# A change to a kernel

A Trainium2 kernel in raw Bass. Each change is traced through the code before it is run; then its result is given, and at the end why.

## The inputs

From the reference program:

~~~python
kernel_name = 'mk_audio_tower_d2_tok_audfeat2048_r4_244dca'
~~~

The reference program's inputs, by name, type and shape:

~~~text
x: float32 [64, 375, 1]
L0_tok_W: float32 [512, 128]
L0_tok_b: float32 [512]
L0_attn_Wq: float32 [512, 512]
L0_attn_Wk: float32 [512, 512]
L0_attn_Wv: float32 [512, 512]
L0_attn_Wp: float32 [512, 512]
L0_ffn_router_w: float32 [512, 16]
L0_ffn_gate_w: float32 [16, 512, 192]
L0_ffn_up_w: float32 [16, 512, 192]
L0_ffn_down_w: float32 [16, 192, 512]
L1_attn_Wq: float32 [512, 512]
L1_attn_Wk: float32 [512, 128]
L1_attn_Wv: float32 [512, 128]
L1_attn_Wo: float32 [512, 512]
L1_ffn_SU_ug: float32 [512]
L1_ffn_SU_dp: float32 [2048]
L1_ffn_Wscale_ug: float32 [4096]
L1_ffn_Wscale_dp: float32 [512]
L1_ffn_W_up: float32 [2048, 512]
L1_ffn_W_gate: float32 [2048, 512]
L1_ffn_W_down: float32 [512, 2048]
~~~

## The kernel

This version passes the check below. Parts that the changes do not touch are left out, as marked.

~~~python
from contextlib import ExitStack
import concourse.bass as bass
from concourse import mybir
F32, F32R, BF16 = mybir.dt.float32, mybir.dt.float32r, mybir.dt.bfloat16
ALU = mybir.AluOpType
ACT = mybir.ActivationFunctionType
AX = mybir.AxisListType.X
P = 128
TILES = 2
TOK = TILES * P
T = 4
C = 512
KC = C // P
H, D = 16, 32
KV = 4
GRP = H // KV
# ... lines 17 to 22 stand in the diff
FC = I // P
FCH = KC * 2 * P
# ... lines 25 to 27 left out
K_ID, K_H, K_REP, K_MASK, K_MNEG, K_REV = 0, 128, 256, 768, 832, 896
K_COLS = 912
class Order:
    def __init__(self, eng, sem):
        self.eng, self.sem, self.n, self.of = eng, sem, 0, [0] * TILES
    def mark(self, ins, tile=None):
        ins.then_inc(self.sem, 1)
        self.n += 1
        self.of = [self.n if tile in (None, t) else n for t, n in enumerate(self.of)]
    def settle(self, tile=None):
        self.eng.wait_ge(self.sem, self.n if tile is None else self.of[tile])
def tower(nc, patches, tok_w, tok_b, att_w, router, moe_gu, moe_dn, l1_w, vec_cols, ws_dp, ffn_w,
          down_w, consts, out):
    with ExitStack() as ctx:
        def sb(name, shape, dt=F32, scope=ctx):
            return scope.enter_context(nc.sbuf_tensor(f"s_{name}", shape, dt))
        def sem(name):
            return ctx.enter_context(nc.semaphore(name))
        bank = [ctx.enter_context(nc.psum_tensor(f"bank{i}", [P, 512], F32)) for i in range(8)]
# ... lines 47 to 52 left out
        with ExitStack() as tail_scope:
            w1_hi = sb("w1_hi", [P, KC, QKV1], F32R, tail_scope)
            w1_lo = sb("w1_lo", [P, KC, QKV1], F32R, tail_scope)
# ... lines 56 to 63 left out
        bias = sb("bias", [P, C])
        wsdp = sb("wsdp", [P, C])
        con = sb("con", [P, K_COLS])
        ident = con[:, K_ID:K_ID + P]
# ... lines 68 to 71 left out
        xt_hi = sb("xt_hi", [P, KC, TOK], F32R)
        xt_lo = sb("xt_lo", [P, KC, TOK], F32R)
        ident_b = sb("ident_b", [P, P], BF16)
        had = sb("had", [P, P], F32R)
        ident_r = sb("ident_r", [E, E], F32R)
        rw_hi = sb("rw_hi", [P, KC, E], F32R)
        rw_lo = sb("rw_lo", [P, KC, E], F32R)
        cols = sb("cols", [P, KC + 3 * FC])
        su_c = cols[:, 0:KC]
        sudp_c, wsu_c, wsg_c = (cols[:, KC + n * FC:KC + (n + 1) * FC] for n in range(3))
# ... lines 82 to 88 stand in the diff
        onesf = sb("onesf", [P, P])
        ld_in, ld_bias, ld_con, ld_small = sem("ld_in"), sem("ld_bias"), sem("ld_con"), sem("ld_small")
        ld_att = [sem(f"ld_att{m}") for m in range(4)]
        ld_gu = [sem(f"ld_gu{s}") for s in range(4)]
        ld_dn = [sem(f"ld_dn{s}") for s in range(2)]
# ... lines 94 to 100 stand in the diff
        sides_ready = sem("sides_ready")
        abs_done, tot_done, tern_ready = sem("abs_done"), sem("tot_done"), sem("tern_ready")
        qx_ready, qxt_done, qxt_ready, qkv0_done = sem("qx_ready"), sem("qxt_done"), sem("qxt_ready"), sem("qkv0_done")
        kvq_ready, scl_done, krep_done, krep_used = sem("kvq_ready"), sem("scl_done"), sem("krep_done"), sem("krep_used")
# ... lines 105 to 115 stand in the diff
        rep1_done = sem("rep1_done")
        hads_ready, xf_done, xfh_ready, xf_ready = sem("hads_ready"), sem("xf_done"), sem("xfh_ready"), sem("xf_ready")
        fwh_ready, fw_ready, fg_done, fu_done = sem("fwh_ready"), sem("fw_ready"), sem("fg_done"), sem("fu_done")
# ... lines 119 to 124 left out
        o1h_ready, o1_ready = sem("o1h_ready"), sem("o1_ready")
        XT_BANK = (1, 1, 1, 2, 1)
        WARM, GAP, FILL = (18, 24, 18), 20, 7
        LAST_REP = (2 * T - 1, 1)
# ... lines 129 to 136 stand in the diff
                A["tern_p"] = sb("tern_p", [P, KC, C], F32R, s2)
                A["sign"] = [sb(f"sign{j}", [P, KC, C], BF16, s2) for j in range(2)]
# ... lines 139 to 141 left out
                A["half"] = sb("half", [P, 4], F32, s2)
# ... lines 143 to 154 left out
                A["sh"] = sb("sh0", [P, 6, TILES, H], F32, s2)
# ... lines 156 to 168 stand in the diff
            L["o_hi"] = sb("o1_hi", [P, KC, C], F32R, s)
            L["o_lo"] = sb("o1_lo", [P, KC, C], F32R, s)
            L["xn"] = sb("xn2", [P, TILES, C], F32, s)
            L["q"] = sb("q1", [P, TILES, C], F32, s)
            L["kv"] = sb("kv1", [P, TILES, 2 * KV * D], F32, s)
# ... lines 174 to 176 left out
            M["w_hi"] = [sb(f"f_hi{j}", [P, KC, 2 * P], F32R, s) for j in range(2)]
            M["w_lo"] = [sb(f"f_lo{j}", [P, KC, 2 * P], F32R, s) for j in range(2)]
            M["hads"] = sb("hads", [P, 2, KC, P], F32R, s)
        with ExitStack() as s:
            M["silu"] = [sb(f"fs{j}", [P, TOK], F32, s) for j in range(2)]
            M["h"] = [sb(f"fh{j}", [P, TOK], F32, s) for j in range(2)]
            M["h_hi"] = [sb(f"fhh{j}", [P, TOK], F32R, s) for j in range(4)]
# ... lines 184 to 194 left out
        down_raw = big_raw[:, :].rearrange("p (f n) -> p f n", f=FC)
        qkv1_raw = l1_raw[:, 0:KC * QKV1].rearrange("p (k n) -> p k n", k=KC)
        o1_raw = l1_raw[:, KC * QKV1:].rearrange("p (k n) -> p k n", k=KC)
        def moe_gu_raw(e):
            return moe_raw[:, e % 4 * KC * GU:(e % 4 + 1) * KC * GU].rearrange("p (k n) -> p k n", k=KC)
        def moe_dn_raw(p):
            at = 4 * KC * GU + p % 2 * 3 * C
# ... lines 202 to 211 stand in the diff
            return ap[:].rearrange("p (a b) n -> p a b n", a=2)[:, :, i]
# ... lines 213 to 223 left out
        def over_d(ap):
            return ap.unsqueeze(2).to_broadcast([P, H, D])
        def over_s(ap):
            return ap.unsqueeze(2).to_broadcast([P, TILES, T, H])
# ... lines 228 to 233 stand in the diff
        def _(sp):
            sp.dma_start(A["patches"][:], patches).then_inc(ld_in, 16)
            sp.dma_start(A["tok_w"][:], tok_w).then_inc(ld_in, 16)
            sp.dma_start(bias[:], tok_b.to_broadcast([P, C])).then_inc(ld_bias, 16)
            sp.dma_start(con[:], consts).then_inc(ld_con, 16)
            for m in range(4):
                sp.dma_start(big_raw[:, m * KC * C:(m + 1) * KC * C], att_w[m]).then_inc(ld_att[m], 16)
            sp.dma_start(cols[:], vec_cols).then_inc(ld_small, 16)
            sp.dma_start(wsdp[:], ws_dp.to_broadcast([P, C])).then_inc(ld_small, 16)
            sp.dma_start(router_raw[:], router).then_inc(ld_small, 16)
            for e in range(2):
                sp.dma_start(moe_gu_raw(e), moe_gu[e]).then_inc(ld_gu[e], 16)
            sp.dma_start(moe_dn_raw(0), moe_dn[0]).then_inc(ld_dn[0], 16)
            for e in range(2, 4):
                sp.dma_start(moe_gu_raw(e), moe_gu[e]).then_inc(ld_gu[e], 16)
            sp.dma_start(moe_dn_raw(1), moe_dn[1]).then_inc(ld_dn[1], 16)
            sp.dma_start(l1_raw[:], l1_w).then_inc(ld_l1, 16)
            sp.wait_ge(tern_ready, 4)
            sp.dma_start(big_raw[:], down_w).then_inc(ld_down, 16)
# ... lines 253 to 262 stand in the diff
                    sp.wait_ge(qkv1_done, 2 * TILES)
                sp.dma_start(ffn_raw[:, 4 * g * FCH:4 * (g + 1) * FCH], ffn_w[g]).then_inc(ld_ffn[g], 16)
            for t in range(TILES):
                sp.wait_ge(out_ready, t + 1)
                sp.dma_start(out[t], h[:, t, :]).then_inc(stored, 16)
# ... lines 268 to 274 stand in the diff
                    pool.tensor_tensor(rstd[:, t:t + 1], vare[:, t:t + 1], neg_half[:], ALU.pow).then_inc(rstd_ready, 1)
# ... lines 276 to 278 left out
            pool.tensor_copy(ident_b[:], ident).then_inc(con_ready, 1)
            pool.tensor_copy(A["rep_b"][:], rep_f).then_inc(con_ready, 1)
            pool.tensor_copy(ident_r[:], ident[0:E, 0:E]).then_inc(con_ready, 1)
# ... lines 282 to 321 stand in the diff
            for k in range(KC):
# ... lines 323 to 334 stand in the diff
            junk = Order(act, act_ord)
            def abs_sums(m):
# ... lines 337 to 342 left out
                act.sem_inc(abs_done, 1)
# ... lines 344 to 347 left out
            def exp(n, src, dst):
                act.wait_ge(arg_ready, n + 1)
                act.activation(dst, src, ACT.Exp).then_inc(exp_done, 1)
            def xt_high(n):
                t = n % TILES
# ... lines 353 to 363 stand in the diff
                    act.wait_ge(tern_ready, m - 1)
                act.activation(A["sign"][m % 2][:], att_raw[m], ACT.Sign, bias=A["half"][:, m:m + 1]
# ... lines 366 to 368 left out
            sign(0)
            for t in range(TILES):
                copy_qxt(t)
# ... lines 372 to 379 stand in the diff
            act.wait_ge(tern_ready, 3)
            for j, scale in enumerate((-1.0, 1.0)):
                junk.mark(act.activation(A["sign"][j][:], att_raw[3], ACT.Sign, bias=A["half"][:, 3:4], scale=scale))
# ... lines 383 to 385 left out
            act.sem_inc(sides_ready, 1)
# ... lines 387 to 389 left out
            def dn_high(p):
                act.wait_ge(ld_dn[p % 2], 16 * (p // 2 + 1))
# ... lines 392 to 452 stand in the diff
            xt_high(9)
            for n in range(2):
                act.wait_ge(xf_done, n + 1)
                act.activation(M["xf_hi"][:, 2 * n:2 * n + 2, :], tb(n, 2)[:].rearrange("p (k n) -> p k n", k=2),
                               ACT.Copy, scale=float(C) ** -0.5).then_inc(xfh_ready, 1)
            def wd_high(c):
                if c == 0:
                    act.wait_ge(fold_done, 1)
                if c >= 4:
                    act.wait_ge(down_done, c - 3)
                act.copy(wd_hi[:, c % 4, :], down_raw[:, c, :]).then_inc(wdh_ready, 1)
# ... lines 464 to 495 left out
        def _(pe):
            def transposes(n, src, t):
                pe.wait_ge(xn_ready, n + 1)
                for k in range(KC):
                    last = pe.transpose(tb(t, XT_BANK[n // 2])[:, k * P:(k + 1) * P], src[:, t, k * P:(k + 1) * P], ident)
                last.then_inc(xnt_done, 1)
            def split_products(dst, x, w_hi, w_lo, first=True, last=True):
                x_hi, x_lo = x
                pe.matmul(dst, x_hi, w_hi, start=first, stop=False)
                pe.matmul(dst, x_hi, w_lo, start=False, stop=False)
                return pe.matmul(dst, x_lo, w_hi, start=False, stop=last)
            def xt(k, t):
                return xt_hi[:, k, t * P:(t + 1) * P], xt_lo[:, k, t * P:(t + 1) * P]
# ... lines 509 to 524 left out
            for t in range(TILES):
                pe.wait_ge(qx_ready, t + 1)
                ps = tb(t, 1)[:].bitcast(BF16)
                for k in range(KC):
                    last = pe.transpose(ps[:, k * P:(k + 1) * P], A["qx"][:, t, k * P:(k + 1) * P], ident_b[:])
# ... lines 530 to 532 left out
            for m in range(3):
                pe.wait_ge(tern_ready, m + 1)
                for t in range(TILES):
                    for k in range(KC):
                        last = pe.matmul(tb(t, (0, 2, 3)[m])[:], A["qxt"][:, t, k, :], tern[m][:, k, :],
# ... lines 538 to 541 left out
            for t in range(TILES):
                for s in range(T):
                    at = (t * T + s) * 2 * H
                    last = pe.matmul(bank[1][:, at:at + 2 * H], rep_f[:, s, :], A["g3"][:, t, 1:3, :], start=True, stop=True)
# ... lines 546 to 562 left out
            for t in range(TILES):
                transposes(t, A["xn"], t)
                keep_warm(bank[3], FILL)
                pe.wait_ge(tern_ready, 4)
                pe.wait_ge(xt_ready, t + 1)
                for k in range(KC):
                    x_hi, x_lo = xt(k, t)
                    pe.matmul(tb(t, 0)[:], x_hi, A["tern_p"][:, k, :], start=(k == 0), stop=False)
                    last = pe.matmul(tb(t, 0)[:], x_lo, A["tern_p"][:, k, :], start=False, stop=(k == KC - 1))
                last.then_inc(proj_done, 1)
                if t == 0:
                    keep_warm(bank[3], GAP)
            transposes(2, B["xn"], 0)
            keep_warm(bank[3], GAP)
            transposes(3, B["xn"], 1)
# ... lines 578 to 642 stand in the diff
            keep_warm(bank[3], FILL)
            pe.wait_ge(w1_ready, KC)
            for t in range(TILES):
                pe.wait_ge(xt_ready, 5 + t)
                for dst, a, b in ((tb(t, 3)[:, 0:QKV1 - C], C, QKV1), (tb(t, 2)[:], 0, C)):
                    for k in range(KC):
                        last = split_products(dst, xt(k, t), w1_hi[:, k, a:b], w1_lo[:, k, a:b], k == 0, k == KC - 1)
                    last.then_inc(qkv1_done, 1)
                pe.wait_ge(kv1_ready, t + 1)
# ... lines 652 to 657 left out
            pe.wait_ge(o1_ready, 1)
            for t in range(TILES):
                pe.wait_ge(xt_ready, 7 + t)
                for k in range(KC):
                    last = split_products(tb(t, 3)[:], xt(k, t), L["o_hi"][:, k, :], L["o_lo"][:, k, :],
# ... lines 663 to 672 left out
            for i in range(KC):
                dst = tb(i // 2, 2)[:, i % 2 * TOK:(i % 2 + 1) * TOK]
                for k in range(KC):
                    sign = bin(i & k).count("1") % 2
                    pe.matmul(dst, M["hads"][:, sign, k, :], xt_hi[:, k, :], start=(k == 0), stop=False)
                    last = pe.matmul(dst, M["hads"][:, sign, k, :], xt_lo[:, k, :], start=False, stop=(k == KC - 1))
# ... lines 679 to 681 left out
            def ffn_gu(f):
# ... lines 683 to 687 left out
                for n, done in ((0, fg_done), (1, fu_done)):
                    dst = tb(j, n)[:, 0:TOK]
# ... lines 690 to 728 left out
        def _(dve):
# ... lines 730 to 755 left out
                dve.tensor_scalar(A["half"][:, a:b], sw, 0.5, None, ALU.mult).then_inc(half_ready, 1)
# ... lines 757 to 784 left out
                dve.scalar_tensor_tensor(tern[m][:], att_raw[m], A["half"][:, m:m + 1], A["sign"][m % 2][:],
                                         ALU.is_gt, ALU.min).then_inc(tern_ready, 1)
# ... lines 787 to 916 left out
            for t in range(TILES):
# ... lines 918 to 936 left out
                dve.scalar_tensor_tensor(h[:, t, :], z[:, t, :], m[:, 3], h[:, t, :], ALU.mult, ALU.add
                                         ).then_inc(h_ready0, 1)
                dve.wait_ge(h_ready0, t + 1)
                moments(t)
# ... lines 941 to 954 stand in the diff
            rev2 = rev.unsqueeze(1).to_broadcast([P, TILES, E])
            dve.wait_ge(router_done, 1)
            scores = bank[4][:, 0:TILES * E].rearrange("p (t e) -> p t e", t=TILES)
            o.mark(dve.tensor_reduce(tops[:, 0, :], scores, AX, ALU.max))
            o.settle()
            dve.tensor_tensor(top[:, 0], scores, over_e(tops[:, 0, :]), ALU.subtract).then_inc(arg_ready, 1)
            dve.wait_ge(exp_done, 2)
            prob = top[:, 1]
            def pick(cand, n):
# ... lines 964 to 972 left out
                o.settle()
# ... lines 974 to 979 stand in the diff
            o.settle()
            o.mark(dve.reciprocal(tops[:, 5, :], tops[:, 4, :]))
# ... lines 982 to 1014 stand in the diff
                    dve.sem_inc(pe_wake, 1)
                else:
                    dve.wait_ge(dn_done, PAIRS)
                o.mark(dve.tensor_tensor(h[:, t, :], tb(t, 0)[:], h[:, t, :], ALU.add), t)
                moments(t)
            for t in range(TILES):
# ... lines 1021 to 1026 stand in the diff
                at = s % 2 * 256 + part * KV * D
                return tb(t, s // 2)[:, at:at + KV * D].rearrange("p (g d) -> p g d", g=KV) \
                    .unsqueeze(2).to_broadcast([P, KV, GRP, D])
# ... lines 1030 to 1032 left out
            for t in range(TILES):
                dve.wait_ge(q1_ready, t + 1)
# ... lines 1035 to 1045 left out
            for t in range(TILES):
                for s in range(T):
                    w = sc[:, 0, t, s, :].rearrange("p (g r) -> p g r", g=KV).unsqueeze(3).to_broadcast([P, KV, GRP, D])
                    o.mark(dve.tensor_tensor(grouped(prod[:, t, s, :]), rep(t, s, 1), w, ALU.mult), t)
                    if t == 0 and s == 0:
                        o.settle(t)
                        dve.sem_inc(pe_wake, 1)
# ... lines 1053 to 1058 stand in the diff
                o.mark(dve.tensor_tensor(h[:, t, :], tb(t, 3)[:], h[:, t, :], ALU.add), t)
                moments(t)
# ... lines 1061 to 1068 left out
            for n in range(2):
                dve.wait_ge(xfh_ready, n + 1)
# ... lines 1071 to 1081 stand in the diff
                odd = tb(1, 3)[:].rearrange("p (i n) -> p i n", i=2)
                o.mark(dve.tensor_tensor(half_rotated[:, 0:2], M["a"][:], odd, ALU.add))
                dve.tensor_tensor(half_rotated[:, 2:4], M["a"][:], odd, ALU.subtract).then_inc(hd_read, 1)
# ... lines 1085 to 1092 left out
            def u_low(g):
                for i in range(2):
                    dve.wait_ge(u_hi, 2 * g + i + 1)
                    dve.tensor_tensor(half_of(M["u_lo"][g % 2], i), half_of(M["u"], i),
                                      half_of(M["u_hi"][g % 2], i).bitcast(F32), ALU.subtract).then_inc(u_ready, 1)
# ... lines 1098 to 1161 left out
    gate, up, down = a["L0_ffn_gate_w"], a["L0_ffn_up_w"], a["L0_ffn_down_w"]
# ... lines 1163 to 1176 left out
    gate, up = (chunked(a[f"L1_ffn_{n}"].T).reshape(P, KC, FC, P) for n in ("W_gate", "W_up"))
# ... lines 1178 to 1188 left out
~~~

## The check

Each version is built for the chip and then run in the instruction-level simulator with its race detector on. The run must end, and the outputs must be finite and agree with the reference within bounds. A version can fail by a data race, a semaphore race, a deadlock, NaN or inf, wrong values, a read of memory that it has not written, or a refusal by the build. The simulator fills memory that was never written with NaN and refuses most reads of bytes that still belong to an earlier tile. The race detector takes semaphore waits and drains, with what follows from them, as order. Queue order serves between TensorE's matmuls and transposes, except in the row-tile case below; on another engine it does not order a compute instruction's write after an earlier compute instruction's read, whatever the distance. It also counts as data races, when nothing orders them, two engines on one PSUM bank and 32-partition quadrant, reads included; two matmuls from different row tiles of one tiling mode into one bank and quadrant; and two Pool instructions in which different Q7 cores both read or both write the same 16 partitions, the cores being counted from each operand's start partition. A wait on an engine's compute instruction covers its earlier compute instructions. Most reads of SBUF or PSUM bytes last written under another tensor's name are refused, padding included.

## Change 1, to the kernel above

~~~diff
--- before.py
+++ after.py
@@ -17,6 +17,9 @@
 QKV1 = C + 2 * KV * D
 E, F = 16, 192
 GU = 2 * F
+MAIN = 2 * P
+REST = GU - MAIN
+UNITS = 3 * E // 2
 PAIRS = E // 2
 MOE_F32 = 4 * KC * GU + 2 * 3 * C
 I = 2048
@@ -82,7 +85,6 @@
         stats = sb("stats", [P, TILES, 6])
         mv = sb("mv", [P, TILES, 2])
         vare = sb("vare", [P, TILES])
-        fold = bias
         rstd = sb("rstd", [P, TILES])
         router_raw = sb("router_raw", [P, KC, E])
         neg_half = sb("neg_half", [P, 1])
@@ -94,7 +96,7 @@
         ld_l1, ld_down = sem("ld_l1"), sem("ld_down")
         ld_ffn = [sem(f"ld_ffn{g}") for g in range(4)]
         stored = sem("stored")
-        dve_ord, act_ord, pool_ord = sem("dve_ord"), sem("act_ord"), sem("pool_ord")
+        dve_ord, act_ord = sem("dve_ord"), sem("act_ord")
         con_ready, pool_con = sem("con_ready"), sem("pool_con")
         emb_done, var_ready, rstd_ready = sem("emb_done"), sem("var_ready"), sem("rstd_ready")
         half_ready, sign_done = sem("half_ready"), sem("sign_done")
@@ -105,11 +107,13 @@
         arg_ready, exp_done = sem("arg_ready"), sem("exp_done")
         xn_ready, xnt_done, xt_hi_ready, xt_ready = sem("xn_ready"), sem("xnt_done"), sem("xt_hi_ready"), sem("xt_ready")
         proj_done = sem("proj_done")
-        rw_ready, router_t_done, st_copied = sem("rw_ready"), sem("router_t_done"), sem("st_copied")
+        rw_ready, sel_ready = sem("rw_ready"), sem("sel_ready")
         router_done, comb_ready, combt_done = sem("router_done"), sem("comb_ready"), sem("combt_done")
         cth_ready, ct_ready = sem("cth_ready"), sem("ct_ready")
         guh_ready, gu_ready, dnh_ready, dn_ready = sem("guh_ready"), sem("gu_ready"), sem("dnh_ready"), sem("dn_ready")
-        gu_part, cb_done, dn_done, fold_done = sem("gu_part"), sem("cb_done"), sem("dn_done"), sem("fold_done")
+        resth_ready, rest_ready = sem("resth_ready"), sem("rest_ready")
+        gate_done, up_done, cb_done = sem("gate_done"), sem("up_done"), sem("cb_done")
+        dn_done, fold_done = sem("dn_done"), sem("fold_done")
         silu_done, mul_done, h_raw, h_hi, h_ready = sem("silu_done"), sem("mul_done"), sem("h_raw"), sem("h_hi"), sem("h_ready")
         w1h_ready, w1_ready = sem("w1h_ready"), sem("w1_ready")
         qkv1_done, q1_ready, kv1_ready = sem("qkv1_done"), sem("q1_ready"), sem("kv1_ready")
@@ -129,8 +133,10 @@
         HALF_AT = (1, 1, 2, 3)
         A, B, L, M = {}, {}, {}, {}
         with ExitStack() as s:
-            B["gu_hi"] = [sb(f"gu_hi{j}", [P, KC, GU], F32R, s) for j in range(2)]
-            B["gu_lo"] = [sb(f"gu_lo{j}", [P, KC, GU], F32R, s) for j in range(2)]
+            B["gu_hi"] = [sb(f"gu_hi{j}", [P, KC, MAIN], F32R, s) for j in range(2)]
+            B["gu_lo"] = [sb(f"gu_lo{j}", [P, KC, MAIN], F32R, s) for j in range(2)]
+            B["rest_hi"] = sb("rest_hi", [P, KC, 2, 2, REST // 2], F32R, s)
+            B["rest_lo"] = sb("rest_lo", [P, KC, 2, 2, REST // 2], F32R, s)
             with ExitStack() as s2:
                 A["patches"] = sb("patches", [P, TOK], F32, s2)
                 A["tok_w"] = sb("tok_w", [P, C], F32, s2)
@@ -156,13 +162,14 @@
             with ExitStack() as s2:
                 B["dn_hi"] = sb("dn_hi", [P, 3, C], F32R, s2)
                 B["dn_lo"] = sb("dn_lo", [P, 3, C], F32R, s2)
-                B["silu"] = [sb(f"silu{j}", [P, 2, TOK], F32, s2) for j in range(2)]
-                B["hm"] = [sb(f"hm{j}", [P, 2, TOK], F32, s2) for j in range(2)]
+                B["silu"] = [sb(f"silu{j}", [P, TOK], F32, s2) for j in range(2)]
+                B["hm"] = [sb(f"hm{j}", [P, TOK], F32, s2) for j in range(4)]
+                B["sel"] = sb("sel", [E, E, P // 2], F32R, s2)
+                B["fold"] = sb("fold", [P, 2, C], F32, s2)
                 B["ht_hi"] = [sb(f"ht_hi{j}", [P, 3, TOK], F32R, s2) for j in range(2)]
                 B["ht_lo"] = [sb(f"ht_lo{j}", [P, 3, TOK], F32R, s2) for j in range(2)]
                 B["top"] = sb("top", [P, 8, TILES, E], F32, s2)
                 B["tops"] = sb("tops", [P, 6, TILES], F32, s2)
-                B["scores_t"] = sb("scores_t", [E, TOK], F32, s2)
                 B["ct_hi"] = sb("ct_hi", [E, TOK], F32R, s2)
                 B["ct_lo"] = sb("ct_lo", [E, TOK], F32R, s2)
         with ExitStack() as s:
@@ -202,10 +209,15 @@
             return moe_raw[:, at:at + 3 * C].rearrange("p (k n) -> p k n", k=3)
         def ffn_chunk_raw(f):
             return ffn_raw[:, f * FCH:(f + 1) * FCH].rearrange("p (k n) -> p k n", k=KC)
-        def rest_half(e):
-            return slice(64 * (e % 2), 64 * (e % 2) + 64)
-        def gate_half(e):
-            return slice(64 - 64 * (e % 2), 128 - 64 * (e % 2))
+        def main_of(e):
+            return moe_gu_raw(e)[:, :, 0:MAIN]
+        def rest_of(e, up):
+            at = MAIN + (REST // 2 if up == e % 2 else 0)
+            return moe_gu_raw(e)[:, :, at:at + REST // 2]
+        def rest_part(name, e, up):
+            return B[name][:, :, up, e % 2, :]
+        def unit_of(e):
+            return 3 * (e // 2) + e % 2
         def rep_count(n, t):
             return TILES * n + t + 1 if n < T else TILES * T + T * t + n - T + 1
         def every_other(ap, i):
@@ -228,6 +240,13 @@
         block = ctx.enter_context(nc.Block())
         def tb(t, n):
             return bank[4 * t + n]
+        def gate_bank(n):
+            return bank[(1, 2, 3)[n % 3]]
+        def up_bank(n):
+            return bank[(5, 6, 7)[n % 3]]
+        def cb_of(n):
+            return (bank[0][:, 0:TOK], bank[0][:, TOK:2 * TOK], bank[4][:, 0:TOK])[n] if n < 3 \
+                else up_bank(n)[:, TOK:2 * TOK]
         def rep_bank(n, t):
             return bank[2] if (n, t) == LAST_REP else tb(t, (0, 2, 3)[n % 3])
         @block.sync
@@ -253,10 +272,12 @@
             for p in range(2, PAIRS):
                 for e in (2 * p, 2 * p + 1):
                     sp.wait_ge(gu_ready, e - 3)
+                    sp.wait_ge(rest_ready, p - 1)
                     sp.dma_start(moe_gu_raw(e), moe_gu[e]).then_inc(ld_gu[e % 4], 16)
                 sp.wait_ge(dn_ready, p - 1)
                 sp.dma_start(moe_dn_raw(p), moe_dn[p]).then_inc(ld_dn[p % 2], 16)
             sp.wait_ge(gu_ready, E)
+            sp.wait_ge(rest_ready, PAIRS)
             sp.wait_ge(dn_ready, PAIRS)
             for g in range(4):
                 if g == 2:
@@ -268,7 +289,6 @@
             sp.wait_ge(stored, 16 * TILES)
         @block.gpsimd
         def _(pool):
-            o = Order(pool, pool_ord)
             def rsqrt(n):
                 for t in range(TILES):
                     pool.wait_ge(var_ready, TILES * n + t + 1)
@@ -282,40 +302,17 @@
             pool.tensor_copy(had[:], con[:, K_H:K_H + P]).then_inc(con_ready, 1)
             pool.wait_ge(pool_con, 1)
             rsqrt(0)
+            pool.wait_ge(sides_ready, 1)
+            pool.wait_ge(tern_ready, 3)
+            pool.wait_ge(kvq_ready, 5)
+            pool.tensor_tensor(A["tern_p"][:], A["sign"][0][:], A["sign"][1][:], ALU.subtract).then_inc(tern_ready, 1)
             for e in range(2):
                 pool.wait_ge(guh_ready, e + 1)
-                pool.tensor_tensor(B["gu_lo"][e][:], moe_gu_raw(e), B["gu_hi"][e][:].bitcast(F32), ALU.subtract
+                pool.tensor_tensor(B["gu_lo"][e][:], main_of(e), B["gu_hi"][e][:].bitcast(F32), ALU.subtract
                                    ).then_inc(gu_ready, 1)
-            pool.wait_ge(sides_ready, 1)
-            pool.wait_ge(tern_ready, 3)
-            pool.tensor_tensor(A["tern_p"][:], A["sign"][0][:], A["sign"][1][:], ALU.subtract).then_inc(tern_ready, 1)
             pool.wait_ge(rw_hi_ready, 1)
             pool.tensor_tensor(rw_lo[:], router_raw[:], rw_hi[:].bitcast(F32), ALU.subtract).then_inc(rw_ready, 1)
             rsqrt(1)
-            pool.wait_ge(ld_down, 16)
-            for lo in range(4):
-                s0, s1, s2, s3 = (down_raw[:, lo + 4 * i, :] for i in range(4))
-                f = fold[:]
-                o.settle()
-                o.mark(pool.tensor_tensor(f, s0, s2, ALU.add))
-                o.mark(pool.tensor_tensor(s2, s0, s2, ALU.subtract))
-                o.settle()
-                o.mark(pool.tensor_tensor(s0, s1, s3, ALU.add))
-                o.mark(pool.tensor_tensor(s3, s1, s3, ALU.subtract))
-                o.settle()
-                o.mark(pool.tensor_tensor(s1, f, s0, ALU.subtract))
-                o.mark(pool.tensor_tensor(s0, f, s0, ALU.add))
-                o.settle()
-                o.mark(pool.tensor_tensor(f, s2, s3, ALU.add))
-                o.mark(pool.tensor_tensor(s3, s2, s3, ALU.subtract))
-                o.settle()
-                o.mark(pool.tensor_copy(s2, f))
-            o.settle()
-            pool.sem_inc(fold_done, 1)
-            for k in range(KC):
-                pool.wait_ge(w1h_ready, k + 1)
-                pool.tensor_tensor(w1_lo[:, k, :], qkv1_raw[:, k, :], w1_hi[:, k, :].bitcast(F32), ALU.subtract
-                                   ).then_inc(w1_ready, 1)
             rsqrt(2)
             pool.wait_ge(ld_small, 48)
             pool.wait_ge(dn_done, PAIRS)
@@ -323,12 +320,6 @@
                 for n, sign in enumerate((1.0, -1.0)):
                     pool.tensor_scalar(M["hads"][:, n, k, :], con[:, K_H:K_H + P], su_c[:, k:k + 1], sign,
                                        ALU.mult, ALU.mult).then_inc(hads_ready, 1)
-            pool.wait_ge(o1h_ready, 1)
-            pool.tensor_tensor(L["o_lo"][:], o1_raw, L["o_hi"][:].bitcast(F32), ALU.subtract).then_inc(o1_ready, 1)
-            for f in range(2):
-                pool.wait_ge(fwh_ready, f + 1)
-                pool.tensor_tensor(M["w_lo"][f][:], ffn_chunk_raw(f), M["w_hi"][f][:].bitcast(F32), ALU.subtract
-                                   ).then_inc(fw_ready, 1)
             rsqrt(3)
         @block.scalar
         def _(act):
@@ -353,11 +344,17 @@
                 act.wait_ge(xnt_done, n + 1)
                 act.copy(xt_hi[:, :, t * P:(t + 1) * P], tb(t, XT_BANK[n // 2])[:].rearrange("p (k n) -> p k n", k=KC)
                          ).then_inc(xt_hi_ready, 1)
-            def gu_high(e):
+            def main_high(e):
                 act.wait_ge(ld_gu[e % 4], 16 * (e // 4 + 1))
                 if e >= 2:
-                    act.wait_ge(gu_part, 3 * (e - 1))
-                act.copy(B["gu_hi"][e % 2][:], moe_gu_raw(e)).then_inc(guh_ready, 1)
+                    act.wait_ge(up_done, unit_of(e - 2) + 1)
+                act.copy(B["gu_hi"][e % 2][:], main_of(e)).then_inc(guh_ready, 1)
+            def rest_high(e):
+                act.wait_ge(ld_gu[e % 4], 16 * (e // 4 + 1))
+                if e >= 2:
+                    act.wait_ge(up_done, e // 2 * 3)
+                act.copy(rest_part("rest_hi", e, 0), rest_of(e, 0))
+                act.copy(rest_part("rest_hi", e, 1), rest_of(e, 1)).then_inc(resth_ready, 1)
             def sign(m):
                 act.wait_ge(half_ready, HALF_AT[m])
                 if m >= 2:
@@ -372,8 +369,9 @@
             sign(1)
             sign(2)
             abs_sums(3)
-            gu_high(0)
-            gu_high(1)
+            for e in range(2):
+                main_high(e)
+                rest_high(e)
             act.wait_ge(ld_small, 48)
             act.copy(rw_hi[:], router_raw[:]).then_inc(rw_hi_ready, 1)
             act.wait_ge(half_ready, HALF_AT[3])
@@ -392,61 +390,81 @@
                 if p >= 1:
                     act.wait_ge(dn_done, p)
                 act.copy(B["dn_hi"][:], moe_dn_raw(p)).then_inc(dnh_ready, 1)
-            def gate_silu(e):
-                j, up, ga = e % 2, rest_half(e), gate_half(e)
-                act.wait_ge(gu_part, 3 * e + 1)
-                act.activation(B["silu"][j][:, 0, :], tb(j, 1)[:, 0:TOK], ACT.Silu).then_inc(silu_done, 1)
-                act.wait_ge(gu_part, 3 * e + 3)
-                act.activation(B["silu"][j][up, 1, :], tb(j, 3)[ga, 0:TOK], ACT.Silu).then_inc(silu_done, 1)
-            def hidden_high(e):
-                j, q, half = e % 2, e // 2 % 2, rest_half(e)
-                act.wait_ge(h_raw, 2 * e + 1)
-                if e >= 4 and j == 0:
-                    act.wait_ge(dn_done, e // 2 - 1)
-                act.copy(B["ht_hi"][q][:, j, :], B["hm"][j][:, 0, :]).then_inc(h_hi, 1)
-                act.wait_ge(h_raw, 2 * e + 2)
-                act.copy(B["ht_hi"][q][half, 2, :], B["hm"][j][half, 1, :]).then_inc(h_hi, 1)
+            def gate_silu(n):
+                act.wait_ge(gate_done, n + 1)
+                if n >= 2:
+                    act.wait_ge(mul_done, n - 1)
+                act.activation(B["silu"][n % 2][:], gate_bank(n)[:, 0:TOK], ACT.Silu).then_inc(silu_done, 1)
+            def hidden_high(n):
+                p, part = n // 3, n % 3
+                act.wait_ge(h_raw, n + 1)
+                if p >= 2:
+                    act.wait_ge(dn_done, p - 1)
+                act.copy(B["ht_hi"][p % 2][:, part, :], B["hm"][n % 4][:]).then_inc(h_hi, 1)
+            def w1_high(k):
+                if k == 0:
+                    act.wait_ge(ld_l1, 16)
+                act.copy(w1_hi[:, k, :], qkv1_raw[:, k, :]).then_inc(w1h_ready, 1)
             xt_high(2)
             xt_high(3)
             act.wait_ge(h_ready0, 2)
-            act.wait_ge(router_t_done, 1)
-            act.copy(B["scores_t"][:], bank[0][0:E, 0:TOK]).then_inc(st_copied, 1)
+            act.copy(B["sel"][:], ident[0:E, 0:E].unsqueeze(2).to_broadcast([E, E, P // 2])).then_inc(sel_ready, 1)
             exp(1, B["top"][:, 0], B["top"][:, 1])
             gate_silu(0)
-            gu_high(2)
+            main_high(2)
+            gate_silu(1)
+            main_high(3)
+            dn_high(0)
+            gate_silu(2)
             act.wait_ge(combt_done, 1)
             act.copy(B["ct_hi"][:], bank[0][0:E, 0:TOK]).then_inc(cth_ready, 1)
-            dn_high(0)
-            for e in range(E):
-                if e >= 1:
-                    gate_silu(e)
-                if 0 < e < E - 2:
-                    gu_high(e + 2)
-                if e % 2 == 0 and e > 0:
-                    dn_high(e // 2)
-                hidden_high(e)
-                if 4 <= e < 4 + KC:
-                    if e == 4:
-                        act.wait_ge(ld_l1, 16)
-                    act.copy(w1_hi[:, e - 4, :], qkv1_raw[:, e - 4, :]).then_inc(w1h_ready, 1)
+            rest_high(2)
+            rest_high(3)
+            gate_silu(3)
+            for n in range(3):
+                hidden_high(n)
+            main_high(4)
+            gate_silu(4)
+            hidden_high(3)
+            main_high(5)
+            gate_silu(5)
+            hidden_high(4)
+            dn_high(1)
+            for p in range(2, PAIRS):
+                rest_high(2 * p)
+                rest_high(2 * p + 1)
+                hidden_high(3 * p - 1)
+                gate_silu(3 * p)
+                if p + 1 < PAIRS:
+                    main_high(2 * p + 2)
+                hidden_high(3 * p)
+                if p < 2 + KC:
+                    w1_high(p - 2)
+                dn_high(p)
+                gate_silu(3 * p + 1)
+                if p + 1 < PAIRS:
+                    main_high(2 * p + 3)
+                hidden_high(3 * p + 1)
+                gate_silu(3 * p + 2)
+            hidden_high(UNITS - 1)
+            act.wait_ge(up_done, UNITS)
+            act.copy(L["o_hi"][:], o1_raw).then_inc(o1h_ready, 1)
             xt_high(4)
             xt_high(5)
             act.wait_ge(dn_done, PAIRS)
-            for t in range(TILES):
-                act.wait_ge(qkv1_done, 2 * t + 1)
-                act.copy(L["kv"][:, t, :], tb(t, 3)[:, 0:2 * KV * D]).then_inc(kv1_ready, 1)
-                act.wait_ge(qkv1_done, 2 * t + 2)
-                act.activation(L["q"][:, t, :], tb(t, 2)[:], ACT.Copy, scale=float(D) ** -0.5).then_inc(q1_ready, 1)
-            act.copy(L["o_hi"][:], o1_raw).then_inc(o1h_ready, 1)
             def f_high(f):
                 if f % 4 == 0:
                     act.wait_ge(ld_ffn[f // 4], 16)
                 if f >= 2:
                     act.wait_ge(fu_done, f - 1)
                 act.copy(M["w_hi"][f % 2][:], ffn_chunk_raw(f)).then_inc(fwh_ready, 1)
+            for t in range(TILES):
+                f_high(t)
+                act.wait_ge(qkv1_done, 2 * t + 1)
+                act.copy(L["kv"][:, t, :], tb(t, 3)[:, 0:2 * KV * D]).then_inc(kv1_ready, 1)
+                act.wait_ge(qkv1_done, 2 * t + 2)
+                act.activation(L["q"][:, t, :], tb(t, 2)[:], ACT.Copy, scale=float(D) ** -0.5).then_inc(q1_ready, 1)
             exp(2, L["sc"][:, 2], L["sc"][:, 3])
-            f_high(0)
-            f_high(1)
             xt_high(6)
             xt_high(7)
             xt_high(8)
@@ -578,65 +596,76 @@
             keep_warm(bank[3], FILL)
             pe.wait_ge(rw_ready, 1)
             pe.wait_ge(xt_ready, 4)
-            for k in range(KC):
-                last = split_products(bank[0][0:E, 0:TOK], (rw_hi[:, k, :], rw_lo[:, k, :]), xt_hi[:, k, :], xt_lo[:, k, :],
-                                      k == 0, k == KC - 1)
-            last.then_inc(router_t_done, 1)
-            def combine(e):
-                dst = tb(e % 2, 2)[:, TOK:2 * TOK]
-                one_e = ident_r[:, e:e + 1].to_broadcast([E, P])
-                pe.matmul(dst, one_e, B["ct_hi"][:], start=True, stop=False)
-                pe.matmul(dst, one_e, B["ct_lo"][:], start=False, stop=True).then_inc(cb_done, 1)
-            def gu(e, parts=range(3)):
-                j = e % 2
-                pe.wait_ge(gu_ready, e + 1)
-                if e >= 2:
-                    pe.wait_ge(silu_done, 2 * e - 2)
-                    pe.wait_ge(h_raw, 2 * e - 2)
-                for n in parts:
-                    dst = tb(j, n + 1)[:, 0:TOK]
+            for t in range(TILES):
+                for k in range(KC):
+                    last = split_products(bank[4][:, t * E:(t + 1) * E], xt(k, t), rw_hi[:, k, :], rw_lo[:, k, :],
+                                          k == 0, k == KC - 1)
+            last.then_inc(router_done, 1)
+            def combine(n):
+                p, part = n // 3, n % 3
+                if part < 2:
+                    pick = ident_r[:, 2 * p + part:2 * p + part + 1].to_broadcast([E, P])
+                else:
+                    pick = B["sel"][:, 2 * p:2 * p + 2, :].rearrange("e j m -> e (j m)")
+                pe.matmul(cb_of(n), pick, B["ct_hi"][:], start=True, stop=False)
+                pe.matmul(cb_of(n), pick, B["ct_lo"][:], start=False, stop=True).then_inc(cb_done, 1)
+            def half_weights(n, k, up):
+                j = n % 3
+                if j < 2:
+                    return (w[j][:, k, up * P:(up + 1) * P] for w in (B["gu_hi"], B["gu_lo"]))
+                return (w[:, k, up, :, :].rearrange("p j m -> p (j m)") for w in (B["rest_hi"], B["rest_lo"]))
+            def unit(n, with_combine=True):
+                p, part = n // 3, n % 3
+                if part < 2:
+                    pe.wait_ge(gu_ready, 2 * p + part + 1)
+                else:
+                    pe.wait_ge(rest_ready, p + 1)
+                if p >= 1:
+                    pe.wait_ge(silu_done, n - 2)
+                    pe.wait_ge(*((mul_done, n - 2) if p == 1 else (h_raw, n - 2)))
+                for up, done in ((0, gate_done), (1, up_done)):
+                    dst = (up_bank if up else gate_bank)(n)[:, 0:TOK]
                     for k in range(KC):
-                        w_hi = B["gu_hi"][j][:, k, n * P:(n + 1) * P]
-                        w_lo = B["gu_lo"][j][:, k, n * P:(n + 1) * P]
+                        w_hi, w_lo = half_weights(n, k, up)
                         pe.matmul(dst, w_hi, xt_hi[:, k, :], start=(k == 0), stop=False)
                         pe.matmul(dst, w_hi, xt_lo[:, k, :], start=False, stop=False)
                         last = pe.matmul(dst, w_lo, xt_hi[:, k, :], start=False, stop=(k == KC - 1))
-                    last.then_inc(gu_part, 1)
-                    if n == 1 and e >= 2:
-                        combine(e)
+                    last.then_inc(done, 1)
+                if with_combine:
+                    combine(n)
+            def dn_part(p, n, t):
+                x = (B["ht_hi"][p % 2][:, n, t * P:(t + 1) * P], B["ht_lo"][p % 2][:, n, t * P:(t + 1) * P])
+                return split_products(tb(t, 0)[:], x, B["dn_hi"][:, n, :], B["dn_lo"][:, n, :],
+                                      p == 0 and n == 0, p == PAIRS - 1 and n == 2)
             def dn(p):
-                q = p % 2
                 pe.wait_ge(dn_ready, p + 1)
                 for n in range(3):
-                    pe.wait_ge(h_ready, 4 * p + (1, 3, 4)[n])
+                    pe.wait_ge(h_ready, 3 * p + n + 1)
                     for t in range(TILES):
-                        x = (B["ht_hi"][q][:, n, t * P:(t + 1) * P], B["ht_lo"][q][:, n, t * P:(t + 1) * P])
-                        last = split_products(tb(t, 0)[:], x, B["dn_hi"][:, n, :], B["dn_lo"][:, n, :],
-                                              p == 0 and n == 0, p == PAIRS - 1 and n == 2)
+                        last = dn_part(p, n, t)
                         if p == PAIRS - 1 and (n, t) == (2, 0):
                             last.then_inc(moe_done, 1)
                 last.then_inc(dn_done, 1)
-            gu(0, (0,))
-            pe.wait_ge(st_copied, 1)
-            for t in range(TILES):
-                last = pe.transpose(bank[4][:, t * E:(t + 1) * E], B["scores_t"][:, t * P:(t + 1) * P], ident[0:E, 0:E])
-            last.then_inc(router_done, 1)
-            gu(0, (1, 2))
-            gu(1, (0,))
+            for n in range(3):
+                unit(n, False)
             pe.wait_ge(comb_ready, 1)
             for t in range(TILES):
                 last = pe.transpose(bank[0][0:E, t * P:(t + 1) * P], B["top"][:, 7, t, :], ident)
             last.then_inc(combt_done, 1)
-            gu(1, (1, 2))
+            unit(3, False)
+            pe.wait_ge(sel_ready, 1)
             pe.wait_ge(ct_ready, 1)
-            combine(0)
-            combine(1)
-            for p in range(PAIRS):
-                if p + 1 < PAIRS:
-                    gu(2 * p + 2)
-                dn(p)
-                if p + 1 < PAIRS:
-                    gu(2 * p + 3)
+            for n in range(4):
+                combine(n)
+            unit(4)
+            dn(0)
+            unit(5)
+            for p in range(2, PAIRS):
+                unit(3 * p)
+                dn(p - 1)
+                unit(3 * p + 1)
+                unit(3 * p + 2)
+            dn(PAIRS - 1)
             warm_up(2, bank[3], WARM[1])
             for t in range(TILES):
                 transposes(4 + t, L["xn"], t)
@@ -941,14 +970,22 @@
             xt_low(2)
             normalised(1, 1, B["xn"]).then_inc(xn_ready, 1)
             xt_low(3)
-            def gu_low(e):
+            def main_low(e):
                 dve.wait_ge(guh_ready, e + 1)
-                dve.tensor_tensor(B["gu_lo"][e % 2][:], moe_gu_raw(e), B["gu_hi"][e % 2][:].bitcast(F32), ALU.subtract
+                dve.tensor_tensor(B["gu_lo"][e % 2][:], main_of(e), B["gu_hi"][e % 2][:].bitcast(F32), ALU.subtract
                                   ).then_inc(gu_ready, 1)
+            def rest_low(p):
+                dve.wait_ge(resth_ready, 2 * p + 2)
+                for j in range(2):
+                    for up in range(2):
+                        last = dve.tensor_tensor(rest_part("rest_lo", 2 * p + j, up), rest_of(2 * p + j, up),
+                                                 rest_part("rest_hi", 2 * p + j, up).bitcast(F32), ALU.subtract)
+                last.then_inc(rest_ready, 1)
             def dn_low(p):
                 dve.wait_ge(dnh_ready, p + 1)
                 dve.tensor_tensor(B["dn_lo"][:], moe_dn_raw(p), B["dn_hi"][:].bitcast(F32), ALU.subtract
                                   ).then_inc(dn_ready, 1)
+            rest_low(0)
             top, tops = B["top"], B["tops"]
             def over_e(ap):
                 return ap.unsqueeze(2).to_broadcast([P, TILES, E])
@@ -974,6 +1011,8 @@
             pick(prob, 0)
             o.mark(dve.scalar_tensor_tensor(top[:, 6], top[:, 4], -2.0, prob, ALU.mult, ALU.add))
             o.settle()
+            dve.wait_ge(gu_ready, 2)
+            main_low(2)
             pick(top[:, 6], 1)
             o.mark(dve.tensor_tensor(tops[:, 4, :], tops[:, 1, :], tops[:, 2, :], ALU.add))
             o.mark(dve.tensor_tensor(top[:, 5], top[:, 4], top[:, 5], ALU.add))
@@ -982,33 +1021,106 @@
             o.mark(dve.tensor_tensor(top[:, 6], prob, top[:, 5], ALU.mult))
             o.settle()
             dve.tensor_tensor(top[:, 7], top[:, 6], over_e(tops[:, 5, :]), ALU.mult).then_inc(comb_ready, 1)
-            dve.wait_ge(gu_ready, 2)
-            gu_low(2)
+            def gate_up(n):
+                dve.wait_ge(silu_done, n + 1)
+                dve.wait_ge(up_done, n + 1)
+                if n >= 3:
+                    dve.wait_ge(cb_done, n + 1)
+                if n >= 4:
+                    dve.wait_ge(h_ready, n - 3)
+                dve.tensor_tensor(B["hm"][n % 4][:], up_bank(n)[:, 0:TOK], B["silu"][n % 2][:], ALU.mult
+                                  ).then_inc(mul_done, 1)
+            def weighted(n):
+                if n < 3:
+                    dve.wait_ge(cb_done, max(n + 1, 2))
+                dve.wait_ge(mul_done, n + 1)
+                dve.tensor_tensor(B["hm"][n % 4][:], cb_of(n), B["hm"][n % 4][:], ALU.mult).then_inc(h_raw, 1)
+            def hidden_low(n):
+                p, part = n // 3, n % 3
+                dve.wait_ge(h_hi, n + 1)
+                dve.tensor_tensor(B["ht_lo"][p % 2][:, part, :], B["hm"][n % 4][:],
+                                  B["ht_hi"][p % 2][:, part, :].bitcast(F32), ALU.subtract).then_inc(h_ready, 1)
+            def w1_low(k):
+                dve.wait_ge(w1h_ready, k + 1)
+                dve.tensor_tensor(w1_lo[:, k, :], qkv1_raw[:, k, :], w1_hi[:, k, :].bitcast(F32), ALU.subtract
+                                  ).then_inc(w1_ready, 1)
+            fold = B["fold"][:]
+            def fold_of(g):
+                return (down_raw[:, 2 * (g // 4) + 4 * i:2 * (g // 4) + 4 * i + 2, :] for i in range(4))
+            def fold_even(g):
+                s0, s1, s2, s3 = fold_of(g)
+                if g == 0:
+                    dve.wait_ge(ld_down, 16)
+                o.settle()
+                o.mark(dve.tensor_tensor(fold, s0, s2, ALU.add))
+                o.mark(dve.tensor_tensor(s2, s0, s2, ALU.subtract))
+            def fold_odd(g):
+                s0, s1, s2, s3 = fold_of(g)
+                o.settle()
+                o.mark(dve.tensor_tensor(s0, s1, s3, ALU.add))
+                o.mark(dve.tensor_tensor(s3, s1, s3, ALU.subtract))
+            def fold_sums(g):
+                s0, s1, s2, s3 = fold_of(g)
+                o.settle()
+                o.mark(dve.tensor_tensor(s1, fold, s0, ALU.subtract))
+                o.mark(dve.tensor_tensor(s0, fold, s0, ALU.add))
+            def fold_rest(g):
+                s0, s1, s2, s3 = fold_of(g)
+                o.settle()
+                o.mark(dve.tensor_tensor(fold, s2, s3, ALU.add))
+                o.mark(dve.tensor_tensor(s3, s2, s3, ALU.subtract))
+                o.settle()
+                o.mark(dve.tensor_copy(s2, fold))
+            def fold_piece(g):
+                (fold_even, fold_odd, fold_sums, fold_rest)[g % 4](g)
+            gate_up(0)
+            gate_up(1)
+            main_low(3)
             dve.wait_ge(cth_ready, 1)
             dve.tensor_tensor(B["ct_lo"][:], bank[0][0:E, 0:TOK], B["ct_hi"][:].bitcast(F32), ALU.subtract
                               ).then_inc(ct_ready, 1)
-            for e in range(E):
-                j, q, half = e % 2, e // 2 % 2, rest_half(e)
-                hm, cb = B["hm"][j], tb(j, 2)[:, TOK:2 * TOK]
-                dve.wait_ge(silu_done, 2 * e + 1)
-                dve.wait_ge(gu_part, 3 * e + 2)
-                dve.wait_ge(cb_done, e + 1)
-                dve.tensor_tensor(hm[:, 0, :], tb(j, 2)[:, 0:TOK], B["silu"][j][:, 0, :], ALU.mult).then_inc(mul_done, 1)
-                dve.wait_ge(silu_done, 2 * e + 2)
-                dve.tensor_tensor(hm[half, 1, :], tb(j, 3)[half, 0:TOK], B["silu"][j][half, 1, :], ALU.mult
-                                  ).then_inc(mul_done, 1)
-                dve.wait_ge(mul_done, 2 * e + 2)
-                dve.tensor_tensor(hm[:, 0, :], cb, hm[:, 0, :], ALU.mult).then_inc(h_raw, 1)
-                dve.tensor_tensor(hm[half, 1, :], cb[half, :], hm[half, 1, :], ALU.mult).then_inc(h_raw, 1)
-                if 0 < e < E - 2:
-                    gu_low(e + 2)
-                if j == 0:
-                    dn_low(e // 2)
-                dve.wait_ge(h_hi, 2 * e + 2)
-                dve.tensor_tensor(B["ht_lo"][q][:, j, :], hm[:, 0, :], B["ht_hi"][q][:, j, :].bitcast(F32), ALU.subtract
-                                  ).then_inc(h_ready, 1)
-                dve.tensor_tensor(B["ht_lo"][q][half, 2, :], hm[half, 1, :], B["ht_hi"][q][half, 2, :].bitcast(F32),
-                                  ALU.subtract).then_inc(h_ready, 1)
+            gate_up(2)
+            for n in range(3):
+                weighted(n)
+            rest_low(1)
+            gate_up(3)
+            dn_low(0)
+            for n in range(3):
+                hidden_low(n)
+            weighted(3)
+            main_low(4)
+            gate_up(4)
+            weighted(4)
+            hidden_low(3)
+            main_low(5)
+            hidden_low(4)
+            fold_piece(0)
+            dn_low(1)
+            gate_up(5)
+            weighted(5)
+            for p in range(2, PAIRS):
+                rest_low(p)
+                hidden_low(3 * p - 1)
+                gate_up(3 * p)
+                weighted(3 * p)
+                if p + 1 < PAIRS:
+                    main_low(2 * p + 2)
+                hidden_low(3 * p)
+                fold_piece(p - 1)
+                if p < 2 + KC:
+                    w1_low(p - 2)
+                dn_low(p)
+                gate_up(3 * p + 1)
+                weighted(3 * p + 1)
+                if p + 1 < PAIRS:
+                    main_low(2 * p + 3)
+                hidden_low(3 * p + 1)
+                gate_up(3 * p + 2)
+                weighted(3 * p + 2)
+            hidden_low(UNITS - 1)
+            fold_piece(PAIRS - 1)
+            o.settle()
+            dve.sem_inc(fold_done, 1)
             for t in range(TILES):
                 if t == 0:
                     dve.wait_ge(moe_done, 1)
@@ -1021,6 +1133,13 @@
                 normalised(2, t, L["xn"]).then_inc(xn_ready, 1)
             xt_low(4)
             xt_low(5)
+            dve.wait_ge(o1h_ready, 1)
+            dve.tensor_tensor(L["o_lo"][:], o1_raw, L["o_hi"][:].bitcast(F32), ALU.subtract).then_inc(o1_ready, 1)
+            def f_low(f):
+                dve.wait_ge(fwh_ready, f + 1)
+                dve.tensor_tensor(M["w_lo"][f % 2][:], ffn_chunk_raw(f), M["w_hi"][f % 2][:].bitcast(F32), ALU.subtract
+                                  ).then_inc(fw_ready, 1)
+            f_low(0)
             def grouped(ap):
                 return ap.rearrange("p (g r d) -> p g r d", g=KV, r=GRP)
             def rep(t, s, part):
@@ -1053,6 +1172,7 @@
                 if t == 1:
                     xt_low(6)
                 sum_values(prod, L["xn"], t).then_inc(xn_ready, 1)
+            f_low(1)
             xt_low(7)
             for t in range(TILES):
                 dve.wait_ge(proj_done, 3 + t)
@@ -1071,11 +1191,6 @@
                 dve.scalar_tensor_tensor(M["xf_lo"][:, 2 * n:2 * n + 2, :], tb(n, 2)[:].rearrange("p (k n) -> p k n", k=2),
                                          float(C) ** -0.5, M["xf_hi"][:, 2 * n:2 * n + 2, :].bitcast(F32),
                                          ALU.mult, ALU.subtract).then_inc(xf_ready, 1)
-            dve.wait_ge(fw_ready, 2)
-            def f_low(f):
-                dve.wait_ge(fwh_ready, f + 1)
-                dve.tensor_tensor(M["w_lo"][f % 2][:], ffn_chunk_raw(f), M["w_hi"][f % 2][:].bitcast(F32), ALU.subtract
-                                  ).then_inc(fw_ready, 1)
             def within_pairs(g):
                 dve.wait_ge(hd_copied, g + 1)
                 dve.wait_ge(hd_done, 4 * g + 4)
~~~

### Trace

1. Hunks in order.
- Constants: `MAIN` = 256, `REST` = 128, `UNITS` = 24.
- The alias `fold = bias` is removed, and so is `pool_ord`.
- Semaphores: `router_t_done`, `st_copied`, `gu_part` go; `sel_ready`, `resth_ready`, `rest_ready`, `gate_done`, `up_done` come.
- `gu_hi`/`gu_lo` shrink to 256 columns; `rest_hi`/`rest_lo` are new.
- `silu` 2×[P,256], `hm` 4×[P,256]; `sel` and `fold` new; `scores_t` gone.
- Helpers `main_of`, `rest_of`, `rest_part`, `unit_of`; `gate_bank` (1,2,3), `up_bank` (5,6,7), `cb_of` (banks 0, 0, 4, then upper half of the up bank).
- SP: extra waits on `rest_ready`.
- Pool: `tern_p` moves ahead of `gu_lo` behind `kvq_ready` 5; the fold, `w1_lo`, `o_lo`, `w_lo` leave.
- ACT: `main_high`, `rest_high`, new `gate_silu`, `hidden_high`, `sel` copy, new schedule; `o_hi` copy and `f_high(0)`, `f_high(1)` move earlier.
- PE: router straight into bank 4; `unit`, `combine`, `dn` rewritten.
- DVE: `main_low`, `rest_low`, `gate_up`, `weighted`, `hidden_low`, `w1_low`, fold pieces, `o_lo`, `f_low`.

2. Space. Per partition: `gu` buffers 24 KiB before; 16 KiB plus 4 KiB of `rest` now. In the inner scope `silu` loses 2 KiB, `hm` stays 4 KiB, `sel` adds 4 KiB, `fold` 4 KiB, `scores_t` frees 1 KiB. Net growth is about 1 KiB in that scope; the total cannot be formed from the printed allocations.

3. Opening schedule: can it stall? PE runs units 0–2 with `gu_ready` 1, 2 (Pool) and `rest_ready` 1 (`rest_low(0)`, before the router chain). DVE `main_low(2)` needs `guh_ready` 3; ACT reaches `main_high(2)` after `exp(1)` and `gate_silu(0)`, with `up_done` 1 from unit 0. `comb_ready` follows. `unit(3)` needs `gu_ready` 3, `silu_done` 1, `mul_done` 1; `gate_up(0)` comes right after `comb_ready`. ACT `gate_silu(2)` needs `mul_done` 1, then the `ct_hi` copy. DVE `ct_lo`, `gate_up(2)`, `weighted(0..2)` need `cb_done` 2, 2, 3; `combine(0..3)` need only `ct_ready` and `sel_ready`. `unit(4)`: `gu_ready` 4, `mul_done` 2. `dn(0)`: `dn_low(0)` and `hidden_low(0..2)`, which need `hidden_high(0..2)` after `gate_silu(3)` (`mul_done` 2). `unit(5)`: `rest_ready` 2, `mul_done` 3. Every wait is reachable.

4. Loop, p = 2. PE: `unit(6)`, `dn(1)`, `unit(7)`, `unit(8)`. `unit(6)` needs `gu_ready` 5, `silu_done` 4, `h_raw` 4, all from the prologue. `hidden_high(6)` needs `dn_done` 1. `dn(1)` needs `h_ready` 4..6; `hidden_low(5)` opens the DVE trip. `dn_high(2)` needs `dn_done` 2 and does not block `dn(1)`. `main_high(6)` waits `up_done` `unit_of(4)+1` = 7, unit 6 being the last reader of `gu_hi[0]`. `rest_high(4)` waits `up_done` 6, after unit 5. Last trip p = 7: units 21–23, `dn(7)` waits `h_ready` 22..24, the last given by `hidden_low(UNITS - 1)`. `gu_ready` ends at 16, `rest_ready` at 8, matching SP. `w1_high` runs for p = 2..5, k = 0..3. No cycle.

5. Bank 4: router scores, then `cb_of(2)`, then `dn(0)` through `tb(1,0)`. Both router groups start in one bank, but t = 0 finishes before t = 1 starts; per the Trainium skill, PSUM — Partial Sum Buffer, a first matmul clears bits, not data. `combine(2)` follows `comb_ready`, after the score reads. `dn(0)` first waits `h_ready` 1: `hidden_low(0)` is a DVE instruction after `weighted(0..2)`, so the wait covers their reads of banks 0 and 4. `max(n + 1, 2)` keeps `weighted(0)` off bank 0 until `combine(1)` ends; `ct_ready` orders the combines after the ACT and DVE reads of bank 0.

6. Up banks shared with `cb`. `gate_up(n)` for n ≥ 3 waits `cb_done` n+1, so PE has left the bank. Is `unit(3)` into bank 5 safe? `mul_done` 1 covers `gate_up(0)`, and `weighted(0)` reads bank 0. For n ≥ 6, `h_raw` n−2 covers `weighted(n-3)`. `combine`'s start follows the finished up group. Gate banks are freed by `silu_done` n−2.

7. SBUF rings. `silu[n%2]` waits `mul_done` n−1. `hm[n%4]` waits `h_ready` n−3, covering `hidden_low(n-4)` and through `h_hi` the ACT read. `gu_lo`, `rest_lo`, `ht_lo`, `dn_lo` are rewritten behind the ACT semaphores, which themselves waited on PE. SP reload of slot e%4 waits `gu_ready` e−3 and `rest_ready` p−1: for p = 2, experts 0 and 1 are fully read. `gu_ready` has two producers; `dve.wait_ge(gu_ready, 2)` precedes DVE's first increment.

8. Values. `rest_of(e, up)` takes columns 256:320 when `up == e % 2`. The old code for even e read the gate at partitions 64:128 and up at 0:64; `rest_of(0, 0)` with `REST // 2` gives 320:384, the gate. Correcting the first sentence: equality selects 320:384. For odd e the gate is 256:320 and `rest_of(1, 0)` gives offset 0. Both agree. `sel` rows give columns 0:64 to expert 2p, 64:128 to 2p+1, as `rest_half` did. `fold_of` covers chunks {0,1}+4i and {2,3}+4i over pieces 0..7.

9. Fold ordering. Is `s2` written after an unordered read? In `fold_even`: `tensor_tensor(fold, s0, s2, add)` reads `s2`, and the next DVE instruction `tensor_tensor(s2, s0, s2, subtract)` writes it with no `o.settle()` between. The check says queue order on an engine other than TensorE does not order a write after an earlier read. The passing Pool code has the same pair under the same check, so the rule and the passing version disagree as read. The pair was accepted on Pool, where the Trainium skill, GPSIMD Engine Reference, gives each core its own partitions in order. For DVE the printed lines supply no semaphore; the pair recurs in `fold_odd` (`s3`), `fold_sums` (`s0`), `fold_rest` (`s3`). One mitigation exists: the second instruction also reads what it writes, as on Pool. The risk stays open but is weakened by the rule naming no Pool exception.

10. Moved writes into aliased scopes. `L["o_hi"]` starts at the bytes of `gu_hi`; `act.wait_ge(up_done, UNITS)` covers the last PE reads. `o_hi` is 8 KiB, exactly the two `gu_hi`; `o_lo` covers `gu_lo`. `f_high(0)` writes `M["w_hi"]`; if the M scope began at the same base it would overwrite `o_hi`, but lines 174–176, which decide this, are left out, and the old Pool code already held `hads` live beside L. `sel` waits `h_ready0` 2, after the attention scope's use. `fold` follows likewise on DVE. The increments of `kvq_ready` are left out. `f_low(0)`, `f_low(1)` now sit on DVE alone, so dropping `wait_ge(fw_ready, 2)` loses nothing. `f_high(0)` waits `ld_ffn[0]`, issued after `dn_ready` 8.

11. Weighing. Counts, banks and index mapping close in steps 3–8. The open items are the read-then-write pairs of step 9, now on DVE, and unseen aliasing in step 10. Among the cross-engine accesses the riskiest is `dn(0)` writing banks 0 and 4 over `cb_of(0..2)`, closed by `pe.wait_ge(h_ready, 3 * p + n + 1)`. The forecast is a pass, with a data race in the fold as the next likeliest result.

Verdict before the run: it passes the check (chance of passing: 62 in 100).

### Result

The version passed the check.

## Why change 1 passed

A near version failed with a data race:

~~~text
RaceCondition: Single-core race (core 0)
WRITE(s_hm0) without proper synchronization with prior op READ(s_hm0) which is DVE instruction #176, but this WRITE is only synchronized with DVE instructions through #174.
Prior Instruction I-3039 : DVE TensorTensor wait:S[h_hi]>=1 out=[dt.float32r@s_ht_lo0_set:[[768, 128], [1, 256]]] in=[dt.float32@s_hm0_set:[[256, 128], [1, 256]], dt.float32@s_ht_hi0_set:[[768, 128], [1, 256]]] op=AluOpType.subtract  update:S[h_ready]++1
[cut]
~~~

From that version to this one:

~~~diff
--- before.py
+++ after.py
@@ -1027,4 +1027,6 @@
                 if n >= 3:
                     dve.wait_ge(cb_done, n + 1)
+                if n >= 4:
+                    dve.wait_ge(h_ready, n - 3)
                 dve.tensor_tensor(B["hm"][n % 4][:], up_bank(n)[:, 0:TOK], B["silu"][n % 2][:], ALU.mult
                                   ).then_inc(mul_done, 1)
~~~

The weakest place is the new four-slot ring `B["hm"][n % 4]`. `gate_up(n)` rewrites the slot that `hidden_low(n-4)` reads, and both run on DVE. The check states that queue order on an engine other than TensorE does not order a write after an earlier read, so a semaphore wait or an explicit drain must stand between them.

`dve.wait_ge(h_ready, n - 3)` supplies the wait. `hidden_low(m)` brings `h_ready` to m+1, so n−3 is the completion of `hidden_low(n-4)`. That instruction waited on `h_hi` n−3, so ACT's read in `hidden_high(n-4)` is covered too.

The near version lacks the line. Its message names the reader I-3039: it waits `h_hi>=1`, reads `s_hm0`, writes `s_ht_lo0` and increments `h_ready`, which is `hidden_low(0)`. The writer is cut from the message; it is likely `gate_up(4)`, the next write of `hm[0]`. Its remaining waits are `silu_done` 5, `up_done` 5 and `cb_done` 5. They lead through `unit(4)`, `main_low(3)`, `ct_lo`, `mul_done` 3 and `h_raw` 3, none of which follows `hidden_low(0)`. The latest order comes from the wait for `mul_done` 4 in `weighted(3)`, which covers `gate_up(3)`; only `dn_low(0)` lies between that and `hidden_low(0)`. This fits the message: ordered through #174, read at #176.

The old loop needed no such line. `dve.wait_ge(mul_done, 2 * e + 2)` in trip e−1 waited on DVE instructions issued after trip e−2's reads of `hm`. Whether the missing wait corrupts data on the chip: not run.

The trace in hindsight. Step 7 decided it: "`hm[n%4]` waits `h_ready` n−3". Step 11 ranked `dn(0)` riskiest among the cross-engine accesses and passed over this ring.

Step 2 miscounts. `rest_hi` and `rest_lo` take 4 KiB each, so the `gu` and `rest` buffers together stay at 24 KiB. The inner scope's own figures, −2, +4, +4 and −1, give a growth of 5 KiB, not 1.

Step 4's "`hidden_low(5)` opens the DVE trip" is inexact: `rest_low(2)` runs first, and `unit(5)` lets its ACT copies through.

Step 8's "takes columns 256:320 when `up == e % 2`" is false; equality gives 320:384, as the step then corrected.

Step 9's doubt is settled for the check: the fold pairs on DVE were accepted. Its Pool explanation was a guess, and why the detector accepts those pairs is not shown. They stand in the passing version.

Steps 2 and 10 rested on left-out allocations and the unseen `kvq_ready` increments. The pass shows that the build found space and that the simulator met no aliasing fault or stall. It settles nothing about the chip.

To carry over. When a change resizes or reschedules a ring of SBUF buffers that DVE both reads and rewrites, find for each rewrite a semaphore wait or an explicit drain that covers the slot's last DVE reader, and count it at the first wrap of the ring. Waits on other engines help only if their chain passes through a DVE instruction at or after that read.
